# A change to a kernel

A Trainium2 kernel in raw Bass. Each change is traced through the code before it is run; then its result is given, and at the end why.

## The inputs

From the reference program:

~~~python
kernel_name = 'mk_cond_resid_d2_seqx_r8_3fe478'
~~~

The reference program's inputs, by name, type and shape:

~~~text
x: float32 [8, 128, 128]
itok_B_0_8: int32 [8]
itok_B_0_2: int32 [8]
L0_cond_W1: float32 [10, 128, 32]
L0_cond_b1: float32 [10, 32]
L0_cond_W2: float32 [10, 32, 128]
L0_cond_b2: float32 [10, 128]
L0_cond_gamma: float32 [10, 128]
L0_cond_beta: float32 [10, 128]
L1_cond_expert_wi: float32 [4, 128, 512]
L1_cond_expert_wo: float32 [4, 512, 128]
L1_cond_share_wi: float32 [3, 128, 512]
L1_cond_share_wo: float32 [3, 512, 128]
L1_cond_gate_vecs: float32 [3, 4]
L1_cond_gate_w1: float32 [512, 128]
L1_cond_gate_w2: float32 [128, 4]
~~~

## The kernel

This version passes the check below.

~~~python
from contextlib import ExitStack
import concourse.bass as bass
from concourse import mybir
def conditional_residual_mlps(
    nc: bass.Bass,
    x: bass.AP,
    language: bass.AP,
    kind: bass.AP,
    W1: bass.AP,
    b1: bass.AP,
    W2: bass.AP,
    b2: bass.AP,
    gamma: bass.AP,
    beta: bass.AP,
    expert_wi: bass.AP,
    expert_wo: bass.AP,
    share_wi: bass.AP,
    share_wo: bass.AP,
    gate_vecs: bass.AP,
    gate_w1: bass.AP,
    gate_w2: bass.AP,
    out: bass.AP,
):
    f32 = mybir.dt.float32
    f32r = mybir.dt.float32r
    i32 = mybir.dt.int32
    ALU = mybir.AluOpType
    ACT = mybir.ActivationFunctionType
    AX = mybir.AxisListType
    B, S, D = x.shape
    L, _, A = W1.shape
    E, _, F = expert_wi.shape
    SH = share_wi.shape[0]
    T = gate_vecs.shape[0]
    G = SH + 1
    P = 128
    HB = P // A
    NH = B // HB
    HT = HB * S
    FC = F // P
    M = SH + E
    EPS = 1e-5
    assert S == P and D == P and HT == 512 and E == T + 1 and NH == 2 and FC == 4
    ALL, PARTS = None, (0, 1)
    SIZES = (2, 3, 4)
    SLOT_OF = [(par, i) for par in range(2) for i in range(len(SIZES))]
    SLOTS = len(SLOT_OF)
    RUNS = ([("shared", 0, m, ALL) for m in range(SH - 1)]
            + [("slot", k) for k in range(SLOTS)]
            + [("shared", 0, SH - 1, ALL)]
            + [("shared", 1, m, part) for part in PARTS for m in range(SH)])
    SETS, RING = SH + SLOTS, 4
    BUFS = SH + RING
    NQ, NK = 2 * len(SIZES), B + 1
    STEPS = {0: {3: 3, 4: 3, 5: -3, 6: 3}, 1: {0: 1, 2: 1, 3: -2, 4: 4, 5: 1, 6: -2, 7: 1}, 2: {0: 4, 4: -4},
             3: {1: -2, 3: 2, 5: -2, 6: 2, 8: -2}, 4: {3: -2, 4: 2, 6: -2}, 5: {4: -2}}
    UNITS = [(r, c) for r in range(len(RUNS)) for c in range(FC)]
    FIRST_SLOT, END_SLOT = SH - 1, SH - 1 + SLOTS
    LAST = len(RUNS) - 1
    GATE_RUN = LAST - SH
    WARM = 8
    NBUF = 3
    AHEAD = NBUF - 1
    PAIR = 2
    PAIRS = B // PAIR
    GATES = [END_SLOT * FC + 6, (GATE_RUN + 1) * FC + 1]
    BY_POOL = (0, 1)
    MIXTURE_AT = [[(4 + i, i % G, 2 + i // G) for i in range(2 * G)],
                  [(4, 0, HB), (5, 0, HB + 1), (6, 1, HB), (7, 1, HB + 1), (9, 2, HB), (10, 2, HB + 1)]]
    E_AT = {(FIRST_SLOT + 3) * FC + 2 + b: [b] for b in range(B)}
    O_AT = {END_SLOT * FC + 2: [0, 1], END_SLOT * FC + 3: [2, 3], END_SLOT * FC + 4: [4]}
    O_AT.update({END_SLOT * FC + b: [b] for b in range(HB + 1, B)})
    SET_ORDER = [0, 1] + list(range(SH, SETS)) + [2]
    HIGH_AT = {2: [(3, 0)], 3: [(3, 1)], 6: [(4, 0)], 7: [(4, 1)], 9: [(5, 0)], 10: [(5, 1)]}
    for n, w in enumerate(SET_ORDER[5:]):
        HIGH_AT.update({(n + 3) * FC: [(w, 0)], (n + 3) * FC + 2: [(w, 1)]})
    RESULTS = {10: 0, 12: 1}
    ctx = ExitStack()
    with ctx:
        def sb(name, shape, dt=f32):
            return ctx.enter_context(nc.sbuf_tensor(name, shape, dt))
        def sem(name):
            return ctx.enter_context(nc.semaphore(name))
        x_in = sb("x_in", [P, B, D])
        lang_p = sb("lang_p", [P, B], i32)
        kind_p = sb("kind_p", [P, B], i32)
        W1s = sb("W1s", [P, B, A])
        W2z = sb("W2z", [P, PAIRS, PAIR, D])
        b1_l = sb("b1_l", [L, A])
        par_l = sb("par_l", [L, 2, D])
        gv = sb("gv", [P, T, E])
        gw1 = sb("gw1", [P, G, D])
        gw2 = sb("gw2", [P, G])
        w_raw = sb("w_raw", [P, 2, BUFS, F])
        ident = sb("ident", [P, P])
        ones = sb("ones", [P, P])
        lang_no = sb("lang_no", [P, 1])
        one = sb("one", [1, 2])
        lang_f = sb("lang_f", [P, B])
        onehot = sb("onehot", [P, B])
        b1_c = sb("b1_c", [PAIR * A, PAIRS])
        cols_c = sb("cols_c", [P, 2, B])
        warm = sb("warm", [P, HT], mybir.dt.bfloat16)
        xT = sb("xT", [P, B * S])
        ha = sb("ha", [P, PAIRS, S])
        xT_beta = sb("xT_beta", [P, B * S])
        z = sb("z", [P, B, D])
        stats = sb("stats", [P, B, 6])
        mv = sb("mv", [P, B, 2])
        eps = sb("eps", [P, 1])
        deviation = sb("deviation", [P, B])
        rstd = sb("rstd", [P, B])
        x1T = sb("x1T", [P, B * S])
        x1hl = sb("x1hl", [P, B, 2, S], f32r)
        xs = sb("xs", [P, B, 2, S], f32r)
        wh = sb("wh", [P, 2, SETS, F], f32r)
        wl = sb("wl", [P, 2, SETS, F], f32r)
        hh = sb("hh", [P, NBUF, HT], f32r)
        hl = sb("hl", [P, NBUF, HT], f32r)
        mix = sb("mix", [P, G, B * S])
        gq = sb("gq", [P, T, E])
        gm = sb("gm", [P, T])
        gs = sb("gs", [P, T])
        kind_f = sb("kind_f", [P, B])
        seq_no = sb("seq_no", [P, NK])
        key = sb("key", [P, B])
        sq = sb("sq", [P, B, B])
        below = sb("below", [P, 2, B])
        split = sb("split", [P, 2])
        reached = sb("reached", [P, 2, NK])
        steps = sb("steps", [P, 2, NQ, NK])
        taken = sb("taken", [P, 2, NQ, NK])
        N_TAB = B + 2 * NQ
        tab = sb("tab", [P, N_TAB])
        tab_i = sb("tab_i", [P, N_TAB], i32)
        of_type = sb("of_type", [P, T, B])
        picked = sb("picked", [P, 2, T, B])
        w_seq = sb("w_seq", [P, 2, B])
        es = sb("es", [P, 2, B, S])
        gprod = sb("gprod", [P, NH, HB, G])
        gmax = sb("gmax", [P, NH, HB])
        ge = sb("ge", [P, NH, HB, G])
        gsum = sb("gsum", [P, NH, HB])
        grec = sb("grec", [P, NH, HB])
        g = sb("g", [P, NH, HB, G])
        prod = sb("prod", [P, G, S])
        prod2 = sb("prod2", [P, G // 2, S])
        prod1 = sb("prod1", [P, PAIR, S])
        comb = sb("comb", [P, B, S])
        o_sb = sb("o_sb", [P, B, D])
        bank = [ctx.enter_context(nc.psum_tensor(f"bank{n}", [P, 512], f32)) for n in range(8)]
        h_ps = bank[0:NBUF]
        b1_ps = bank[1]
        cols_ps = bank[0]
        acc = bank[3:5]
        xt_ps = [bank[5], bank[3]]
        w1_ps = bank[6]
        y_ps = [bank[7], bank[4], bank[5], bank[7]]
        zt_ps = [bank[1:3], [bank[6], bank[5]]]
        gh_ps = bank[6]
        gl_ps = gh_ps[:, P:]
        last_acc = bank[7]
        t_ps = [bank[5], bank[5], bank[0], bank[1]]
        s_lang, s_kind, s_b1in, s_par, s_gv, s_gate = (
            sem(n) for n in ("s_lang", "s_kind", "s_b1in", "s_par", "s_gv", "s_gate"))
        s_x = [sem(f"s_x_half{h}") for h in range(NH)]
        s_w1 = [sem(f"s_w1_half{h}") for h in range(NH)]
        s_w2 = [sem(f"s_w2_half{h}") for h in range(NH)]
        s_wi = [sem(f"s_wi{w}") for w in range(SETS)]
        s_wo = [sem(f"s_wo{w}") for w in range(SETS)]
        s_ident = sem("s_ident")
        s_gb = sem("s_gb")
        s_ones = sem("s_ones")
        s_langno = sem("s_langno")
        s_zero = sem("s_zero")
        s_onehot = sem("s_onehot")
        s_warm = sem("s_warm")
        s_one = sem("s_one")
        s_cols = sem("s_cols")
        s_colsc = sem("s_colsc")
        s_b1c = sem("s_b1c")
        s_b1p = sem("s_b1p")
        s_xt = sem("s_xt")
        s_xtc = [sem(f"s_xtc_half{h}") for h in range(NH)]
        s_eps = sem("s_eps")
        s_dev = sem("s_dev")
        s_h0 = sem("s_h0")
        s_h0a = sem("s_h0a")
        s_hot = sem("s_hot")
        s_y = sem("s_y")
        s_xb = sem("s_xb")
        s_stat = sem("s_stat")
        s_mv = sem("s_mv")
        s_rstd = sem("s_rstd")
        s_z = sem("s_z")
        s_zt = sem("s_zt")
        s_x1 = sem("s_x1")
        s_x1h = sem("s_x1h")
        s_x1l = sem("s_x1l")
        s_wh = [sem(f"s_wh{w}") for w in range(SETS)]
        s_wl = [sem(f"s_wl{w}") for w in range(SETS)]
        s_mm1 = sem("s_mm1")
        s_hh = sem("s_hh")
        s_hl = sem("s_hl")
        s_mm2 = sem("s_mm2")
        s_out = sem("s_out")
        s_gvq = sem("s_gvq")
        s_gve = sem("s_gve")
        s_seqno = sem("s_seqno")
        s_steps = sem("s_steps")
        s_tab = sem("s_tab")
        s_wseq = sem("s_wseq")
        s_xs = sem("s_xs")
        s_back = sem("s_back")
        s_ec_even = sem("s_ec_even")
        s_ec = sem("s_ec")
        s_ga = sem("s_ga")
        s_gp = sem("s_gp")
        s_gl = sem("s_gl")
        s_gd = sem("s_gd")
        s_ge = sem("s_ge")
        s_g = sem("s_g")
        s_comb = sem("s_comb")
        s_ot = sem("s_ot")
        s_o = sem("s_o")
        s_store = sem("s_store")
        s_part = sem("s_part")
        s_dve = sem("s_dve")
        s_pool = sem("s_pool")
        def half(h):
            return slice(h * HB, (h + 1) * HB)
        def cols(h):
            return slice(h * HT, (h + 1) * HT)
        def seq(b):
            return slice(b * S, (b + 1) * S)
        def pair(n):
            return slice(n * PAIR * S, (n + 1) * PAIR * S)
        def on_all(row):
            return row.rearrange("(a b) -> a b", a=1).to_broadcast([P, B])
        def set_of(r):
            return RUNS[r][2] if RUNS[r][0] == "shared" else r - FIRST_SLOT + SH
        def buf(w):
            return w if w < SH else SH + (w - SH) % RING
        def place(k, what):
            return B + SLOTS * what + k
        def size(k):
            return SIZES[SLOT_OF[k][1]]
        def tokens(row, part):
            if part is ALL:
                return row
            n = S // len(PARTS)
            return row.rearrange("p (s t) -> p s t", t=S)[:, :, part * n:(part + 1) * n]
        def packed(row, r):
            run = RUNS[r]
            if run[0] == "shared":
                return row if run[3] is ALL else row[:, 0:HT // len(PARTS)].rearrange("p (s t) -> p s t", s=HB)
            return row[:, 0:size(run[1]) * S].rearrange("p (s t) -> p s t", t=S)
        def acc_of(r):
            if RUNS[r][0] != "shared":
                return packed(acc[r % 2][:, :], r)
            _, h, m, part = RUNS[r]
            return tokens((last_acc if part is not ALL and m == SH - 1 else acc[r % 2])[:, :], part)
        results = list(RESULTS.values()) + list(range(len(RESULTS), PAIRS))
        block = ctx.enter_context(nc.Block())
        def loaded(engine, name, row, tops):
            regs = [engine.alloc_register(f"{name}{n}") for n in range(len(tops))]
            engine.reg_load(regs, row)
            return [engine.snap(reg, min_val=0, max_val=top) for reg, top in zip(regs, tops)]
        def load_starts(engine):
            engine.wait_ge(s_tab, 1)
            return loaded(engine, "start", tab_i[0:1, place(0, 0):place(SLOTS, 0)], [B - size(k) for k in range(SLOTS)])
        def load_adapters(engine, h, js):
            first, last = h * HB + js[0], h * HB + js[-1]
            langs = loaded(engine, f"lang{first}_", lang_p[0:1, first:last + 1], [L - 1] * len(js))
            for j, lang in zip(js, langs):
                engine.dma_start(W1s[:, h * HB + j, :],
                                 W1[bass.ds(lang, 1), :, :].rearrange("l d a -> (l d) a")).then_inc(s_w1[h], 16)
            engine.wait_ge(s_zero, 1)
            for j, lang in zip(js, langs):
                n, i = divmod(h * HB + j, PAIR)
                engine.dma_start(W2z[A * i:A * i + A, n, i, :],
                                 W2[bass.ds(lang, 1), :, :].rearrange("l a d -> (l a) d")).then_inc(s_w2[h], 16)
        def load_wi(engine, w, src):
            if w >= SH + RING:
                engine.wait_ge(s_wl[w - RING], 2)
            engine.dma_start(w_raw[:, 0, buf(w), :], src).then_inc(s_wi[w], 16)
        def load_wo(engine, w, src):
            engine.dma_start(w_raw[:, 1, buf(w), :].rearrange("p (c d) -> p c d", d=D),
                             src.rearrange("(c p) d -> p c d", p=P)).then_inc(s_wo[w], 16)
        @block.sync
        def _(sp):
            sp.dma_start(lang_p[:, :], on_all(language)).then_inc(s_lang, 16)
            sp.dma_start(x_in[:, half(0), :], x[half(0), :, :].rearrange("b s d -> s b d")).then_inc(s_x[0], 16)
            sp.dma_start(kind_p[:, :], on_all(kind)).then_inc(s_kind, 16)
            sp.dma_start(x_in[:, half(1), :], x[half(1), :, :].rearrange("b s d -> s b d")).then_inc(s_x[1], 16)
            def load_slot(k):
                e = experts[k]
                load_wi(sp, SH + k, expert_wi[bass.ds(e, 1), :, :].rearrange("e d f -> (e d) f"))
                load_wo(sp, SH + k, expert_wo[bass.ds(e, 1), :, :].rearrange("e f d -> (e f) d"))
            sp.wait_ge(s_lang, 16)
            load_adapters(sp, 0, (0, 1))
            load_adapters(sp, 1, range(HB))
            load_wi(sp, 1, share_wi[1, :, :])
            load_wo(sp, 1, share_wo[1, :, :])
            sp.wait_ge(s_tab, 1)
            experts = loaded(sp, "expert", tab_i[0:1, place(0, 1):place(SLOTS, 1)], [E - 1] * SLOTS)
            for k in range(RING):
                load_slot(k)
            ranks = loaded(sp, "rank", tab_i[0:1, 0:B], [B - 1] * B)
            def placed(b):
                return xs[:, :, :, :].bitcast(f32)[:, bass.ds(ranks[b], 1), :, :]
            def given(b):
                return x1hl[:, b:b + 1, :, :].bitcast(f32)
            sp.wait_ge(s_x1h, PAIRS // 2)
            sp.wait_ge(s_x1l, PAIRS // 2)
            for b in range(HB):
                sp.dma_start(placed(b), given(b)).then_inc(s_xs, 16)
            for w in range(SH - 1, SH):
                load_wi(sp, w, share_wi[w, :, :])
                load_wo(sp, w, share_wo[w, :, :])
            sp.dma_start(gw1[:, :, :], gate_w1.rearrange("(i p) d -> p i d", p=P)).then_inc(s_gate, 16)
            sp.dma_start(gw2[:, :], gate_w2).then_inc(s_gate, 16)
            for k in range(RING, SLOTS):
                load_slot(k)
            sp.wait_ge(s_x1h, PAIRS)
            sp.wait_ge(s_x1l, PAIRS)
            for b in range(HB, B):
                sp.dma_start(given(b), placed(b)).then_inc(s_back, 16)
            for i, n in enumerate(results):
                b = slice(n * PAIR, (n + 1) * PAIR)
                sp.wait_ge(s_o, i + 1)
                sp.dma_start(out[b, :, :].rearrange("b s d -> s b d"), o_sb[:, b, :]).then_inc(s_store, 16)
            sp.wait_ge(s_store, 16 * PAIRS)
        @block.gpsimd
        def _(pool):
            chain = [0]
            def link(ins):
                chain[0] += 1
                ins.then_inc(s_pool, 1)
                pool.wait_ge(s_pool, chain[0])
            for k in range(P // A):
                nc.gpsimd.iota(lang_no[A * k:A * k + A, :], pattern=[[0, 1]], base=0, channel_multiplier=1,
                               allow_small_or_imprecise_dtypes=True).then_inc(s_langno, 1)
            pool.wait_ge(s_langno, P // A)
            nc.gpsimd.iota(seq_no[:, :], pattern=[[1, NK]], base=0, channel_multiplier=0,
                           allow_small_or_imprecise_dtypes=True).then_inc(s_seqno, 1)
            link(nc.gpsimd.memset(ident[:, :], 0.0))
            nc.gpsimd.affine_select(out=ident[:, :], in_=ident[:, :], compare_op=ALU.not_equal, fill=1.0,
                                    base=0, pattern=[[-1, P]], channel_multiplier=1).then_inc(s_ident, 1)
            pool.dma_start(par_l[:, 0, :], gamma).then_inc(s_gb, 16)
            pool.dma_start(par_l[:, 1, :], beta).then_inc(s_gb, 16)
            pool.wait_ge(s_zero, 1)
            for i in range(PAIR):
                k = A * (PAIR + i)
                pool.dma_start(W2z[k:k + L, :, i, :], b2.rearrange("l (n d) -> l n d", n=1)
                               .to_broadcast([L, PAIRS, D])).then_inc(s_par, 16)
            pool.dma_start(gv[:, :, :].rearrange("p t e -> p (t e)"),
                           gate_vecs.rearrange("(o t) e -> o (t e)", o=1).to_broadcast([P, T * E])).then_inc(s_gv, 16)
            nc.gpsimd.memset(eps[:, :], EPS).then_inc(s_eps, 1)
            link(nc.gpsimd.memset(steps[:, :, :, :], 0.0))
            for q, at in STEPS.items():
                for k, v in at.items():
                    nc.gpsimd.memset(steps[:, :, q, k:k + 1], float(v)).then_inc(s_steps, 1)
            for par in range(2):
                nc.gpsimd.memset(steps[:, par, len(SIZES):, 0:1], 2.0 + par).then_inc(s_steps, 1)
            def add_beta(h):
                pool.wait_ge(s_colsc, 1)
                pool.wait_ge(s_xtc[h], 1)
                for b in range(h * HB, (h + 1) * HB):
                    nc.gpsimd.tensor_scalar(xT_beta[:, seq(b)], xT[:, seq(b)], cols_c[:, 1, b:b + 1], None,
                                            ALU.add).then_inc(s_xb, 1)
            def weights_low(w, ks=(0, 1)):
                for k in ks:
                    pool.wait_ge(s_wh[w], k + 1)
                    nc.gpsimd.tensor_tensor(wl[:, k, w, :], w_raw[:, k, buf(w), :],
                                            wh[:, k, w, :].bitcast(f32), ALU.subtract).then_inc(s_wl[w], 1)
            def sequence_weights():
                pool.wait_ge(s_tab, 1)
                pool.wait_ge(s_gvq, 2)
                link(nc.gpsimd.tensor_tensor(gq[:, :, :], gq[:, :, :], gm[:, :].unsqueeze(2).to_broadcast([P, T, E]),
                                             ALU.mult))
                for par, ts, e in ((0, slice(0, 1), 0), (0, slice(1, 3), 2), (1, slice(0, 2), 1), (1, slice(2, 3), 3)):
                    n = ts.stop - ts.start
                    link(nc.gpsimd.tensor_tensor(picked[:, par, ts, :], of_type[:, ts, :],
                                                 gq[:, ts, e:e + 1].to_broadcast([P, n, B]), ALU.mult))
                link(nc.gpsimd.tensor_tensor(w_seq[:, :, :], picked[:, :, 0, :], picked[:, :, 1, :], ALU.add))
                nc.gpsimd.tensor_tensor(w_seq[:, :, :], w_seq[:, :, :], picked[:, :, 2, :], ALU.add).then_inc(s_wseq, 1)
            add_beta(0)
            weights_low(0, (0,))
            weights_low(0, (1,))
            add_beta(1)
            weights_low(1)
            for w in SET_ORDER[2:6]:
                weights_low(w)
            sequence_weights()
            for w in SET_ORDER[6:]:
                weights_low(w)
            pool.wait_ge(s_g, 1)
            for b in BY_POOL:
                link(nc.gpsimd.tensor_tensor(prod[:, :, :], mix[:, :, seq(b)],
                                             g[:, 0, b, :].unsqueeze(2).to_broadcast([P, G, S]), ALU.mult))
                link(nc.gpsimd.tensor_tensor(prod2[:, :, :], prod[:, 0:2, :], prod[:, 2:4, :], ALU.add))
                link(nc.gpsimd.tensor_tensor(prod1[:, 0, :], prod2[:, 0, :], prod2[:, 1, :], ALU.add))
                nc.gpsimd.tensor_tensor(comb[:, b, :], prod1[:, 0, :], x1T[:, seq(b)], ALU.add).then_inc(s_part, 1)
            pool.wait_ge(s_g, 2)
            n, b, j = PAIRS - 1, slice(B - PAIR, B), slice(HB - PAIR, HB)
            pool.wait_ge(s_out, LAST - 1)
            link(nc.gpsimd.tensor_tensor(prod[:, :, :].rearrange("p (i b) s -> p i b s", i=2),
                                         mix[:, 0:2, pair(n)].rearrange("p i (b s) -> p i b s", s=S),
                                         g[:, 1, j, 0:2].rearrange("p b i -> p i b").unsqueeze(3)
                                         .to_broadcast([P, 2, PAIR, S]), ALU.mult))
            link(nc.gpsimd.tensor_tensor(prod2[:, :, :], prod[:, 0:2, :], prod[:, 2:4, :], ALU.add))
            link(nc.gpsimd.tensor_tensor(prod1[:, :, :], prod2[:, :, :],
                                         x1T[:, pair(n)].rearrange("p (b s) -> p b s", s=S), ALU.add))
            pool.wait_ge(s_out, LAST)
            link(nc.gpsimd.tensor_tensor(prod[:, 0:2, :], mix[:, 2, pair(n)].rearrange("p (b s) -> p b s", s=S),
                                         g[:, 1, j, 2:3].to_broadcast([P, PAIR, S]), ALU.mult))
            nc.gpsimd.tensor_tensor(comb[:, b, :], prod1[:, :, :], prod[:, 0:2, :], ALU.add).then_inc(s_part, 1)
        @block.scalar
        def _(act):
            act.wait_ge(s_one, 1)
            nc.scalar.activation(one[:, 1:2], one[:, 0:1], ACT.Sqrt)
            act.dma_start(b1_l[:, :], b1).then_inc(s_b1in, 16)
            act.wait_ge(s_lang, 16)
            load_adapters(act, 0, (2, 3))
            load_wi(act, 0, share_wi[0, :, :])
            load_wo(act, 0, share_wo[0, :, :])
            def standard_deviation(n):
                act.wait_ge(s_eps, 1)
                act.wait_ge(s_mv, PAIR * (n + 1))
                b = slice(n * PAIR, (n + 1) * PAIR)
                nc.scalar.activation(deviation[:, b], mv[:, b, 1], ACT.Sqrt, bias=eps[:, :]).then_inc(s_dev, 1)
            def adapter_relu(h):
                act.wait_ge(s_h0, h + 1)
                act.wait_ge(s_b1c, 1)
                for n in (2 * h, 2 * h + 1):
                    nc.scalar.activation(ha[0:PAIR * A, n, :], w1_ps[0:PAIR * A, seq(n)], ACT.Relu,
                                         bias=b1_c[:, n:n + 1]).then_inc(s_h0a, 1)
            def x1_high(n):
                act.wait_ge(s_x1, n + 1)
                if n >= PAIRS // 2:
                    for b in range(n * PAIR, (n + 1) * PAIR):
                        ins = nc.scalar.activation(xs[:, bass.ds(ranks[b], 1), 0, :],
                                                   x1T[:, seq(b)].rearrange("p (a s) -> p a s", a=1), ACT.Copy)
                    ins.then_inc(s_x1h, 1)
                    return
                nc.scalar.activation(x1hl[:, n * PAIR:(n + 1) * PAIR, 0, :],
                                     x1T[:, pair(n)].rearrange("p (b s) -> p b s", s=S), ACT.Copy).then_inc(s_x1h, 1)
            def weights_high(w, k):
                act.wait_ge((s_wi, s_wo)[k][w], 16)
                nc.scalar.activation(wh[:, k, w, :], w_raw[:, k, buf(w), :], ACT.Copy).then_inc(s_wh[w], 1)
            def hidden_high(u):
                act.wait_ge(s_mm1, u + 1)
                if u >= NBUF:
                    act.wait_ge(s_mm2, u - NBUF + 1)
                r = UNITS[u][0]
                nc.scalar.activation(packed(hh[:, u % NBUF, :], r), packed(h_ps[u % NBUF][:, :], r),
                                     ACT.Relu).then_inc(s_hh, 1)
            def shared_output(r):
                _, h, m, part = RUNS[r]
                act.wait_ge(s_mm2, (r + 1) * FC)
                dst, src = tokens(mix[:, 1 + m, cols(h)], part), acc_of(r)
                if r == GATE_RUN:
                    dst, src = dst[:, :, 0], src[:, :, 0]
                nc.scalar.activation(dst, src, ACT.Copy).then_inc(s_out, 1)
            def slot_output(r):
                act.wait_ge(s_mm2, (r + 1) * FC)
                k = RUNS[r][1]
                if SLOT_OF[k][1]:
                    act.wait_ge(s_out, r)
                nc.scalar.activation(es[:, SLOT_OF[k][0], bass.ds(starts[k], size(k)), :], acc_of(r),
                                     ACT.Copy).then_inc(s_out, 1)
            def gate_exp(h):
                act.wait_ge(s_gd, h + 1)
                nc.scalar.activation(ge[:, h, :, :], ge[:, h, :, :], ACT.Exp).then_inc(s_ge, 1)
            def result(n):
                act.wait_ge(s_ot, results.index(n) + 1)
                nc.scalar.activation(o_sb[:, n * PAIR:(n + 1) * PAIR, :].rearrange("p b d -> p (b d)"),
                                     t_ps[n][:, 0:PAIR * S], ACT.Copy).then_inc(s_o, 1)
            def gate_vec_exp():
                act.wait_ge(s_gvq, 1)
                nc.scalar.activation(gq[:, :, :], gq[:, :, :], ACT.Exp).then_inc(s_gve, 1)
            adapter_relu(0)
            act.wait_ge(s_xt, 2)
            nc.scalar.activation(xT[:, cols(1)], xt_ps[1][:, :], ACT.Copy).then_inc(s_xtc[1], 1)
            act.wait_ge(s_tab, 1)
            table = loaded(act, "table", tab_i[0:1, HB:place(SLOTS, 0)],
                           [B - 1] * HB + [B - size(k) for k in range(SLOTS)])
            ranks, starts = dict(zip(range(HB, B), table)), table[HB:]
            standard_deviation(0)
            weights_high(0, 0)
            standard_deviation(1)
            adapter_relu(1)
            weights_high(0, 1)
            x1_high(0)
            x1_high(1)
            for u, (r, c) in enumerate(UNITS):
                hidden_high(u)
                if u == 0:
                    standard_deviation(2)
                    standard_deviation(3)
                if u < 2:
                    weights_high(1, u)
                if u in (3, 4):
                    x1_high(u - 1)
                if u == 8:
                    gate_vec_exp()
                for w, k in HIGH_AT.get(u, ()):
                    weights_high(w, k)
                if r and c == (2 if r <= FIRST_SLOT else 1):
                    if RUNS[r - 1][0] == "shared":
                        shared_output(r - 1)
                    else:
                        slot_output(r - 1)
                for h in range(NH):
                    if u == GATES[h] + 3:
                        gate_exp(h)
                if u - AHEAD - GATES[0] in RESULTS:
                    result(RESULTS[u - AHEAD - GATES[0]])
            result(2)
        @block.vector
        def _(dve):
            chain = [0]
            def link(ins):
                chain[0] += 1
                ins.then_inc(s_dve, 1)
                dve.wait_ge(s_dve, chain[0])
            nc.vector.memset(warm[:, :], 0.0).then_inc(s_warm, 1)
            nc.vector.memset(one[:, 0:1], 1.0).then_inc(s_one, 1)
            nc.vector.memset(W2z[:, :, :, :], 0.0).then_inc(s_zero, 1)
            nc.vector.memset(ones[:, :], 1.0).then_inc(s_ones, 1)
            dve.wait_ge(s_lang, 16)
            link(nc.vector.tensor_copy(lang_f[:, :], lang_p[:, :]))
            dve.wait_ge(s_langno, P // A)
            nc.vector.tensor_scalar(onehot[:, :], lang_f[:, :], lang_no[:, :], None, ALU.is_equal).then_inc(s_onehot, 1)
            dve.wait_ge(s_onehot, 1)
            for i in range(PAIR):
                rows = slice(A * (PAIR + i), A * (PAIR + i) + A)
                nc.vector.tensor_copy(ha[rows, :, :], onehot[rows, i:B:PAIR].unsqueeze(2)
                                      .to_broadcast([A, PAIRS, S])).then_inc(s_hot, 1)
            def tt(dst, a, b, op):
                link(nc.vector.tensor_tensor(dst, a, b, op))
            def stt(dst, a, scalar, b, op0, op1):
                link(nc.vector.scalar_tensor_tensor(out=dst, in0=a, scalar=scalar, in1=b, op0=op0, op1=op1))
            def total(dst, src):
                link(nc.vector.tensor_reduce(dst, src, AX.X, ALU.add))
            def one_seq(row):
                return row.rearrange("p (a s) -> p a s", a=1)
            def across(v, n):
                return v.unsqueeze(1).to_broadcast([P, n, v.shape[1]])
            def down(v, n):
                return v.unsqueeze(2).to_broadcast([P, v.shape[1], n])
            def sort_by_type():
                dve.wait_ge(s_kind, 16)
                dve.wait_ge(s_seqno, 1)
                no_b = seq_no[:, 0:B]
                link(nc.vector.tensor_copy(kind_f[:, :], kind_p[:, :]))
                tt(below[:, :, :], across(kind_f[:, :], 2), down(seq_no[:, 1:3], B), ALU.is_lt)
                total(split[:, :], below[:, :, :])
                tt(of_type[:, :, :], across(kind_f[:, :], T), down(seq_no[:, 0:T], B), ALU.is_equal)
                tt(reached[:, :, :], down(split[:, :], NK), across(seq_no[:, :], 2), ALU.is_ge)
                stt(key[:, :], kind_f[:, :], float(B), no_b, ALU.mult, ALU.add)
                tt(sq[:, :, :], across(key[:, :], B), down(key[:, :], B), ALU.is_lt)
                total(tab[:, 0:B], sq[:, :, :])
            def window_tables():
                dve.wait_ge(s_steps, sum(len(at) for at in STEPS.values()) + 2)
                tt(taken[:, :, :, :], steps[:, :, :, :], reached[:, :, :].unsqueeze(2).to_broadcast([P, 2, NQ, NK]),
                   ALU.mult)
                total(tab[:, B:].rearrange("p (w s i) -> p s w i", w=2, s=2),
                      taken[:, :, :, :].rearrange("p s (w i) k -> p s w i k", w=2))
                nc.vector.tensor_copy(tab_i[:, :], tab[:, :]).then_inc(s_tab, 1)
            def gate_vec_shift():
                dve.wait_ge(s_gv, 16)
                link(nc.vector.tensor_scalar(gv[:, :, :], gv[:, :, :], 10.0, None, ALU.mult))
                link(nc.vector.tensor_reduce(gm[:, :], gv[:, :, :], AX.X, ALU.max))
                nc.vector.tensor_tensor(gq[:, :, :], gv[:, :, :], gm[:, :].unsqueeze(2).to_broadcast([P, T, E]),
                                        ALU.subtract).then_inc(s_gvq, 1)
            def gate_vec_sum():
                dve.wait_ge(s_gve, 1)
                link(nc.vector.tensor_reduce(gs[:, :], gq[:, :, :], AX.X, ALU.add))
                nc.vector.reciprocal(gm[:, :], gs[:, :]).then_inc(s_gvq, 1)
            def load_ranks(lo, hi):
                dve.wait_ge(s_tab, 1)
                return dict(zip(range(lo, hi), loaded(dve, f"rank{lo}_", tab_i[0:1, lo:hi], [B - 1] * (hi - lo))))
            def norm_stats(n):
                dve.wait_ge(s_y, n + 1)
                for b in range(n * PAIR, (n + 1) * PAIR):
                    nc.vector.bn_stats(stats[:, b, :], y_ps[n][:, seq(b % PAIR)]).then_inc(s_stat, 1)
                for b in range(n * PAIR, (n + 1) * PAIR):
                    dve.wait_ge(s_stat, b + 1)
                    nc.vector.bn_aggr(mv[:, b, :], stats[:, b, :]).then_inc(s_mv, 1)
            def norm_apply(n):
                dve.wait_ge(s_dev, n + 1)
                both = slice(n * PAIR, (n + 1) * PAIR)
                nc.vector.reciprocal(rstd[:, both], deviation[:, both]).then_inc(s_rstd, 1)
                dve.wait_ge(s_rstd, n + 1)
                for b in range(n * PAIR, (n + 1) * PAIR):
                    dve.wait_ge(s_mv, b + 1)
                    nc.vector.tensor_scalar(z[:, b, :], y_ps[n][:, seq(b % PAIR)], mv[:, b, 0:1], rstd[:, b:b + 1],
                                            ALU.subtract, ALU.mult).then_inc(s_z, 1)
            def x1_transposed(n):
                h, k = divmod(n, 2)
                dve.wait_ge(s_zt, n + 1)
                dve.wait_ge(s_xb, PAIR * (n + 1))
                for i in range(PAIR):
                    b = n * PAIR + i
                    ins = nc.vector.scalar_tensor_tensor(out=x1T[:, seq(b)], in0=zt_ps[h][k][:, seq(i)],
                                                         scalar=cols_c[:, 0, b:b + 1], in1=xT_beta[:, seq(b)],
                                                         op0=ALU.mult, op1=ALU.add)
                ins.then_inc(s_x1, 1)
            def x1_low(n):
                dve.wait_ge(s_x1h, n + 1)
                if n >= PAIRS // 2:
                    for b in range(n * PAIR, (n + 1) * PAIR):
                        place_b = bass.ds(ranks[b], 1)
                        ins = nc.vector.tensor_tensor(xs[:, place_b, 1, :], one_seq(x1T[:, seq(b)]),
                                                      xs[:, place_b, 0, :].bitcast(f32), ALU.subtract)
                    ins.then_inc(s_x1l, 1)
                    return
                b = slice(n * PAIR, (n + 1) * PAIR)
                nc.vector.tensor_tensor(x1hl[:, b, 1, :], x1T[:, pair(n)].rearrange("p (b s) -> p b s", s=S),
                                        x1hl[:, b, 0, :].bitcast(f32), ALU.subtract).then_inc(s_x1l, 1)
            def hidden_low(u):
                dve.wait_ge(s_hh, u + 1)
                r = UNITS[u][0]
                nc.vector.scalar_tensor_tensor(out=packed(hl[:, u % NBUF, :], r),
                                               in0=packed(h_ps[u % NBUF][:, :], r), scalar=0.0,
                                               in1=packed(hh[:, u % NBUF, :].bitcast(f32), r), op0=ALU.max,
                                               op1=ALU.subtract).then_inc(s_hl, 1)
            def even_part(b):
                dve.wait_ge(s_out, FIRST_SLOT + len(SIZES))
                dve.wait_ge(s_wseq, 1)
                nc.vector.tensor_scalar(one_seq(mix[:, 0, seq(b)]), es[:, 0, bass.ds(ranks[b], 1), :],
                                        w_seq[:, 0, b:b + 1], None, ALU.mult).then_inc(s_ec_even, 1)
            def odd_part(b):
                dve.wait_ge(s_out, END_SLOT)
                dve.wait_ge(s_ec_even, b + 1)
                nc.vector.scalar_tensor_tensor(out=one_seq(mix[:, 0, seq(b)]), in0=es[:, 1, bass.ds(ranks[b], 1), :],
                                               scalar=w_seq[:, 1, b:b + 1], in1=one_seq(mix[:, 0, seq(b)]),
                                               op0=ALU.mult, op1=ALU.add).then_inc(s_ec, 1)
            def gate_products(h):
                dve.wait_ge(s_ga, h + 1)
                nc.vector.scalar_tensor_tensor(out=gprod[:, h, :, :],
                                               in0=gh_ps[:, 0:HB].unsqueeze(2).to_broadcast([P, HB, G]), scalar=0.0,
                                               in1=gw2[:, :].unsqueeze(1).to_broadcast([P, HB, G]), op0=ALU.max,
                                               op1=ALU.mult).then_inc(s_gp, 1)
            def gate_shift(h):
                dve.wait_ge(s_gl, h + 1)
                logits = gl_ps[:, 0:HB * G].rearrange("p (b g) -> p b g", g=G)
                link(nc.vector.tensor_reduce(gmax[:, h, :], logits, AX.X, ALU.max))
                nc.vector.tensor_tensor(ge[:, h, :, :], logits, gmax[:, h, :].unsqueeze(2).to_broadcast([P, HB, G]),
                                        ALU.subtract).then_inc(s_gd, 1)
            def gate_weights(h):
                dve.wait_ge(s_ge, h + 1)
                link(nc.vector.tensor_reduce(gsum[:, h, :], ge[:, h, :, :], AX.X, ALU.add))
                link(nc.vector.reciprocal(grec[:, h, :], gsum[:, h, :]))
                nc.vector.tensor_tensor(g[:, h, :, :], ge[:, h, :, :], grec[:, h, :].unsqueeze(2).to_broadcast([P, HB, G]),
                                        ALU.mult).then_inc(s_g, 1)
                dve.wait_ge(s_g, h + 1)
            done = {}
            def mixture_term(i, b):
                if b in done:
                    dve.wait_ge(s_dve, done[b])
                if i == 0:
                    dve.wait_ge(s_ec, b + 1)
                h, j = divmod(b, HB)
                ins = nc.vector.scalar_tensor_tensor(
                    out=comb[:, b, :], in0=mix[:, i, seq(b)] if h == 0 or i < G - 1 else last_acc[:, seq(j)],
                    scalar=g[:, h, j, i:i + 1], in1=comb[:, b, :] if i else x1T[:, seq(b)],
                    op0=ALU.mult, op1=ALU.add)
                if i == G - 1:
                    ins.then_inc(s_comb, 1)
                else:
                    chain[0] += 1
                    ins.then_inc(s_dve, 1)
                    done[b] = chain[0]
            dve.wait_ge(s_xt, 1)
            nc.vector.tensor_copy(xT[:, cols(0)], xt_ps[0][:, :]).then_inc(s_xtc[0], 1)
            dve.wait_ge(s_b1p, 1)
            nc.vector.tensor_copy(b1_c[:, :], b1_ps[0:PAIR * A, 0:PAIRS]).then_inc(s_b1c, 1)
            sort_by_type()
            window_tables()
            dve.wait_ge(s_cols, 1)
            nc.vector.tensor_copy(cols_c[:, :, :].rearrange("p n b -> p (n b)"), cols_ps[:, 0:2 * B]).then_inc(s_colsc, 1)
            norm_stats(0)
            norm_stats(1)
            norm_apply(0)
            norm_apply(1)
            dve.wait_ge(s_colsc, 1)
            x1_transposed(0)
            x1_transposed(1)
            x1_low(0)
            x1_low(1)
            norm_stats(2)
            norm_stats(3)
            for u, (r, c) in enumerate(UNITS):
                hidden_low(u)
                if u in (0, 1):
                    norm_apply(u + 2)
                if u in (2, 3):
                    x1_transposed(u)
                if u == 4:
                    ranks = load_ranks(HB, B)
                if u == 5:
                    x1_low(2)
                    x1_low(3)
                if u == 7:
                    gate_vec_shift()
                if u == 10:
                    gate_vec_sum()
                if u == 14:
                    ranks.update(load_ranks(0, HB))
                for b in E_AT.get(u, ()):
                    even_part(b)
                for b in O_AT.get(u, ()):
                    odd_part(b)
                for h in range(NH):
                    if u == GATES[h] + 2:
                        gate_products(h)
                        gate_shift(h)
                    if u == GATES[h] + 3:
                        gate_weights(h)
                    for at, i, b in MIXTURE_AT[h]:
                        if u == GATES[h] + at:
                            if h and i and b == HB:
                                dve.wait_ge(s_out, LAST - 2 + i)
                            mixture_term(i, b)
            dve.wait_ge(s_mm2, len(UNITS))
            for b in range(HB, B):
                if b == B - PAIR:
                    dve.wait_ge(s_part, len(BY_POOL) + 1)
                mixture_term(G - 1, b)
            dve.wait_ge(s_ot, PAIRS)
            dve.wait_ge(s_o, PAIRS - 1)
            nc.vector.tensor_copy(o_sb[:, B - PAIR:B, :].rearrange("p b d -> p (b d)"),
                                  t_ps[PAIRS - 1][:, 0:PAIR * S]).then_inc(s_o, 1)
        @block.tensor
        def _(pe):
            def transpose_x(h):
                pe.wait_ge(s_x[h], 16)
                for j in range(HB):
                    mm = nc.tensor.transpose(xt_ps[h][:, seq(j)], x_in[:, h * HB + j, :], ident[:, :])
                mm.then_inc(s_xt, 1)
            def adapter_in(h):
                pe.wait_ge(s_xtc[h], 1)
                pe.wait_ge(s_w1[h], 16 * HB)
                if h:
                    pe.wait_ge(s_h0a, PAIR)
                for j in range(HB):
                    n, i = divmod(h * HB + j, PAIR)
                    mm = nc.tensor.matmul(w1_ps[A * i:A * i + A, seq(n)], W1s[:, h * HB + j, :], xT[:, seq(h * HB + j)],
                                          start=True, stop=True, skip_group_check=True)
                mm.then_inc(s_h0, 1)
            def adapter_bias():
                for i in range(PAIR):
                    mm = nc.tensor.matmul(b1_ps[A * i:A * i + A, 0:PAIRS], b1_l[:, :], onehot[0:L, i:B:PAIR],
                                          start=True, stop=True, skip_group_check=True)
                mm.then_inc(s_b1p, 1)
            def residual(n):
                if n == 2:
                    pe.wait_ge(s_xtc[0], 1)
                if n == 3:
                    pe.wait_ge(s_z, PAIR)
                nc.tensor.matmul(y_ps[n][:, pair(0)], ident[:, :], x_in[:, n * PAIR:(n + 1) * PAIR, :], start=True,
                                 stop=False, skip_group_check=True)
            def adapter_out(h):
                pe.wait_ge(s_w2[h], 16 * HB)
                if h == 0:
                    pe.wait_ge(s_par, 16 * PAIR)
                    pe.wait_ge(s_hot, PAIR)
                for n in (2 * h, 2 * h + 1):
                    pe.wait_ge(s_h0a, n + 1)
                    nc.tensor.matmul(y_ps[n][:, pair(0)], ha[:, n, :], W2z[:, n, :, :],
                                     start=False, stop=True, skip_group_check=True).then_inc(s_y, 1)
            def transpose_z(n):
                h, k = divmod(n, 2)
                pe.wait_ge(s_z, PAIR * (n + 1))
                if n == 2:
                    pe.wait_ge(s_h0a, PAIRS)
                for i in range(PAIR):
                    mm = nc.tensor.transpose(zt_ps[h][k][:, seq(i)], z[:, n * PAIR + i, :], ident[:, :])
                mm.then_inc(s_zt, 1)
            def first_product(u):
                r, c = UNITS[u]
                run, w = RUNS[r], set_of(r)
                if c == 0 and r <= END_SLOT:
                    pe.wait_ge(s_wh[w], 1)
                    pe.wait_ge(s_wl[w], 1)
                if run == ("slot", 0) and c == 0:
                    pe.wait_ge(s_xs, 16 * HB)
                    pe.wait_ge(s_x1h, PAIRS)
                    pe.wait_ge(s_x1l, PAIRS)
                if run == ("shared", 1, 0, PARTS[0]) and c == 0:
                    pe.wait_ge(s_back, 16 * HB)
                if u >= NBUF:
                    pe.wait_ge(s_hl, u - NBUF + 1)
                dst, chunk = packed(h_ps[u % NBUF][:, :], r), slice(c * P, (c + 1) * P)
                if run[0] == "slot":
                    high, low = (xs[:, bass.ds(starts[run[1]], size(run[1])), i, :] for i in range(2))
                else:
                    n = S // len(PARTS)
                    part = slice(0, S) if run[3] is ALL else slice(run[3] * n, (run[3] + 1) * n)
                    high, low = (x1hl[:, half(run[1]), i, part] for i in range(2))
                nc.tensor.matmul(dst, wh[:, 0, w, chunk], high, start=True, stop=False)
                nc.tensor.matmul(dst, wl[:, 0, w, chunk], high, start=False, stop=False)
                nc.tensor.matmul(dst, wh[:, 0, w, chunk], low, start=False, stop=True).then_inc(s_mm1, 1)
            def opening_products():
                w = set_of(0)
                pe.wait_ge(s_wh[w], 1)
                pe.wait_ge(s_wl[w], 1)
                for n in range(PAIRS // 2):
                    pe.wait_ge(s_x1h, n + 1)
                    high, low = (x1hl[:, n * PAIR:(n + 1) * PAIR, i, :] for i in range(2))
                    def with_high(u):
                        dst, chunk = h_ps[u][:, pair(n)], slice(u * P, (u + 1) * P)
                        nc.tensor.matmul(dst, wh[:, 0, w, chunk], high, start=True, stop=False, skip_group_check=True)
                        nc.tensor.matmul(dst, wl[:, 0, w, chunk], high, start=False, stop=False, skip_group_check=True)
                    def with_low(u):
                        return nc.tensor.matmul(h_ps[u][:, pair(n)], wh[:, 0, w, u * P:(u + 1) * P], low, start=False,
                                                stop=True, skip_group_check=True)
                    with_high(0)
                    if n == 0:
                        with_high(1)
                        pe.wait_ge(s_x1l, 1)
                        with_low(0)
                        with_low(1)
                    else:
                        pe.wait_ge(s_x1l, 2)
                        with_low(0).then_inc(s_mm1, 1)
                        with_high(1)
                        with_low(1).then_inc(s_mm1, 1)
            def second_product(u):
                r, c = UNITS[u]
                w, dst, chunk = set_of(r), acc_of(r), slice(c * P, (c + 1) * P)
                hi, lo = (packed(v[:, u % NBUF, :], r) for v in (hh, hl))
                if c == 0 and r <= END_SLOT:
                    pe.wait_ge(s_wh[w], 2)
                    pe.wait_ge(s_wl[w], 2)
                pe.wait_ge(s_hh, u + 1)
                if c == 0 and r >= 2:
                    pe.wait_ge(s_out, r - 1)
                nc.tensor.matmul(dst, wh[:, 1, w, chunk], hi, start=(c == 0), stop=False)
                nc.tensor.matmul(dst, wl[:, 1, w, chunk], hi, start=False, stop=False)
                pe.wait_ge(s_hl, u + 1)
                nc.tensor.matmul(dst, wh[:, 1, w, chunk], lo, start=False, stop=(c == FC - 1)).then_inc(s_mm2, 1)
            def gate_hidden(h):
                for i in range(G):
                    mm = nc.tensor.matmul(gh_ps[:, 0:HB], gw1[:, i, :], mix[:, i, cols(h)][:, 0:HT:S],
                                          start=(i == 0), stop=(i == G - 1))
                mm.then_inc(s_ga, 1)
            def gate_logits(h):
                pe.wait_ge(s_gp, h + 1)
                nc.tensor.matmul(gl_ps[:, 0:HB * G], ones[:, :], gprod[:, h, :, :].rearrange("p b g -> p (b g)"),
                                 start=True, stop=True).then_inc(s_gl, 1)
            def transpose_result(n):
                if n < PAIRS // 2 and results.index(n):
                    pe.wait_ge(s_o, results.index(n))
                for i in range(PAIR):
                    b, dst = n * PAIR + i, t_ps[n][:, seq(i)]
                    if b in BY_POOL:
                        pe.wait_ge(s_part, BY_POOL.index(b) + 1)
                    else:
                        pe.wait_ge(s_comb, b + 1 - len(BY_POOL))
                    mm = nc.tensor.transpose(dst, comb[:, b, :], ident[:, :])
                mm.then_inc(s_ot, 1)
            def raise_clock():
                for _ in range(WARM):
                    nc.tensor.matmul(acc[1][:, :], warm[:, 0:P], warm[:, :], start=True, stop=True)
            pe.wait_ge(s_warm, 1)
            raise_clock()
            pe.wait_ge(s_ident, 1)
            transpose_x(0)
            pe.wait_ge(s_onehot, 1)
            pe.wait_ge(s_b1in, 16)
            adapter_bias()
            residual(0)
            residual(1)
            pe.wait_ge(s_gb, 32)
            for n in range(2):
                mm = nc.tensor.matmul(cols_ps[:, n * B:(n + 1) * B], par_l[:, n, :], onehot[0:L, :],
                                      start=True, stop=True)
            mm.then_inc(s_cols, 1)
            adapter_in(0)
            transpose_x(1)
            adapter_out(0)
            residual(2)
            starts = load_starts(pe)
            adapter_in(1)
            transpose_z(0)
            residual(3)
            transpose_z(1)
            adapter_out(1)
            opening_products()
            for u, (r, c) in enumerate(UNITS):
                if u + AHEAD < len(UNITS):
                    first_product(u + AHEAD)
                for h in range(NH):
                    if u == GATES[h] + 1:
                        gate_logits(h)
                second_product(u)
                if u in (1, 2):
                    transpose_z(u + 1)
                for h in range(NH):
                    if u == GATES[h]:
                        pe.wait_ge(s_out, (END_SLOT + 1, GATE_RUN + 1)[h])
                        pe.wait_ge(s_ec, HB * (h + 1))
                        if h == 0:
                            pe.wait_ge(s_gate, 32)
                            pe.wait_ge(s_ones, 1)
                        gate_hidden(h)
                if u - GATES[0] in RESULTS:
                    transpose_result(RESULTS[u - GATES[0]])
            for n in range(PAIRS // 2, PAIRS):
                transpose_result(n)
_INS = ['x', 'itok_B_0_8', 'itok_B_0_2', 'L0_cond_W1', 'L0_cond_b1', 'L0_cond_W2', 'L0_cond_b2', 'L0_cond_gamma',
        'L0_cond_beta', 'L1_cond_expert_wi', 'L1_cond_expert_wo', 'L1_cond_share_wi', 'L1_cond_share_wo',
        'L1_cond_gate_vecs', 'L1_cond_gate_w1', 'L1_cond_gate_w2']
def kernel(**inputs):
    import numpy as _np
    import concourse.bacc as _bacc
    from concourse import mybir as _mybir
    from concourse.bass_utils import run_bass_kernel_spmd as _run
    nc = _bacc.Bacc("TRN2", target_bir_lowering=False, num_devices=1)
    arrays, args = {}, []
    for name in _INS:
        a = _np.ascontiguousarray(inputs[name])
        arrays[f"in_{name}_dram"] = a
        args.append(nc.dram_tensor(f"in_{name}_dram", a.shape, _mybir.dt.from_np(a.dtype), kind="ExternalInput").ap())
    shape = inputs['x'].shape
    args.append(nc.dram_tensor("out_0_dram", shape, _mybir.dt.from_np(_np.dtype('float32')),
                               kind="ExternalOutput").ap())
    conditional_residual_mlps(nc, *args)
    r = _run(nc, [arrays], core_ids=[0])
    return r.results[0]["out_0_dram"]
~~~

## The check

Each version is built for the chip and then run in the instruction-level simulator with its race detector on. The run must end, and the outputs must be finite and agree with the reference within bounds. A version can fail by a data race, a semaphore race, a deadlock, NaN or inf, wrong values, a read of memory that it has not written, or a refusal by the build. The simulator fills memory that was never written with NaN and refuses most reads of bytes that still belong to an earlier tile.

## Change 1, to the kernel above

~~~diff
--- before.py
+++ after.py
@@ -225,6 +225,7 @@
         s_o = sem("s_o")
         s_store = sem("s_store")
         s_part = sem("s_part")
+        s_early = sem("s_early")
         s_dve = sem("s_dve")
         s_pool = sem("s_pool")
         def half(h):
@@ -410,6 +411,7 @@
                                          g[:, 1, j, 0:2].rearrange("p b i -> p i b").unsqueeze(3)
                                          .to_broadcast([P, 2, PAIR, S]), ALU.mult))
             link(nc.gpsimd.tensor_tensor(prod2[:, :, :], prod[:, 0:2, :], prod[:, 2:4, :], ALU.add))
+            pool.wait_ge(s_early, PAIR)
             link(nc.gpsimd.tensor_tensor(prod1[:, :, :], prod2[:, :, :],
                                          x1T[:, pair(n)].rearrange("p (b s) -> p b s", s=S), ALU.add))
             pool.wait_ge(s_out, LAST)
@@ -674,6 +676,17 @@
                     chain[0] += 1
                     ins.then_inc(s_dve, 1)
                     done[b] = chain[0]
+            def last_term(b, part, into):
+                n = S // len(PARTS)
+                ts = slice(part * n, part * n + n)
+                return nc.vector.scalar_tensor_tensor(
+                    out=into[:, ts], in0=last_acc[:, seq(b - HB)][:, ts], scalar=g[:, 1, b - HB, G - 1:G],
+                    in1=into[:, ts], op0=ALU.mult, op1=ALU.add)
+            def early_into_comb(b):
+                dve.wait_ge(s_dve, done[b])
+                chain[0] += 1
+                last_term(b, 0, comb[:, b, :]).then_inc(s_dve, 1)
+                done[b] = chain[0]
             dve.wait_ge(s_xt, 1)
             nc.vector.tensor_copy(xT[:, cols(0)], xt_ps[0][:, :]).then_inc(s_xtc[0], 1)
             dve.wait_ge(s_b1p, 1)
@@ -720,6 +733,13 @@
                         gate_shift(h)
                     if u == GATES[h] + 3:
                         gate_weights(h)
+                    if h and u == GATES[h] + 3:
+                        dve.wait_ge(s_mm2, (GATE_RUN + 1) * FC)
+                        for b in range(B - PAIR, B):
+                            last_term(b, 0, x1T[:, seq(b)]).then_inc(s_early, 1)
+                    if h and u == GATES[h] + 8:
+                        for b in range(HB, B - PAIR):
+                            early_into_comb(b)
                     for at, i, b in MIXTURE_AT[h]:
                         if u == GATES[h] + at:
                             if h and i and b == HB:
@@ -729,7 +749,9 @@
             for b in range(HB, B):
                 if b == B - PAIR:
                     dve.wait_ge(s_part, len(BY_POOL) + 1)
-                mixture_term(G - 1, b)
+                if b in done:
+                    dve.wait_ge(s_dve, done[b])
+                last_term(b, 1, comb[:, b, :]).then_inc(s_comb, 1)
             dve.wait_ge(s_ot, PAIRS)
             dve.wait_ge(s_o, PAIRS - 1)
             nc.vector.tensor_copy(o_sb[:, B - PAIR:B, :].rearrange("p b d -> p (b d)"),
~~~

### Trace

1. The hunks, in order.
- A new semaphore `s_early` is added.
- Pool waits `s_early >= PAIR` before the link that adds `x1T[:, pair(3)]` into `prod1`.
- Two DVE helpers are new. `last_term(b, part, into)` reads one 64-token half of `last_acc` (bank 7), `g[:, 1, b-HB, 3:4]` and `into`, and writes `into`. `early_into_comb(b)` does this with part 0 and `comb[:, b, :]`, on the `s_dve` chain.
- In the DVE loop, at `GATES[1] + 3`, part 0 goes into `x1T` for b = 6, 7. At `GATES[1] + 8`, part 0 goes into `comb` for b = 4, 5.
- The DVE tail now adds part 1 only, into `comb` for b = 4..7, and increments `s_comb`.

2. Constants. The input shapes and the asserts give B=8, S=D=128, HB=4, A=32, T=3, E=4. Pool's `prod` halves and `for w in range(SH - 1, SH)` fit SH=3, G=4. RUNS are: r=0,1 shared; 2..7 slots; 8 shared; 9,10,11 half 1 part 0 with m=0,1,2; 12,13,14 half 1 part 1. LAST=14, GATE_RUN=11, and there are 60 units. GATES = [38, 49]. The new places are therefore u=52 and u=57.

3. Which bank holds the last expert? `acc_of` gives `last_acc` for m=2 with a part: r=11 writes tokens 0..63 of each sequence in bank 7, and r=14 writes tokens 64..127 of the same bank. r=12 uses `acc[0]` (bank 3) and r=13 uses `acc[1]` (bank 4). PE therefore writes bank 7 in units 44..47 and again in units 56..59.

4. Is the u=52 read complete data? `dve.wait_ge(s_mm2, (GATE_RUN + 1) * FC)` is 48, which unit 47 reaches. `g[:, 1]` is written by `gate_weights(1)` at the same u, just before, and that function ends in `dve.wait_ge(s_g, h + 1)`. Both operands are ready.

5. Does the u=52 read meet another user of bank 7? ACT's `shared_output(11)` reads column 0 at u=49 (r=12, c=1), and `hidden_low(52)` waits `s_hh >= 53`, whose increment is issued later on ACT's strict FIFO. `gate_weights(1)` also waits for `s_ge` from the exp at u=52. PE's next write to bank 7 is `second_product(56)`, preceded by `first_product(58)` with `s_hl >= 56`. That count comes from `hidden_low(55)`, three iterations after the u=52 reads on the FIFO DVE queue. Closed on both sides.

6. Does the write into `x1T` for b=6, 7 hurt a reader? Earlier readers are `x1_high(3)` on ACT at u=4 and `x1_low(3)` at u=5, both long before through the `s_hh` chain. `MIXTURE_AT[1]` names only b = 4 and 5. The remaining reader is Pool's `prod1` link, now behind `pool.wait_ge(s_early, PAIR)`; exactly two increments exist. The DVE does not wait for Pool's last part until after the loop, so no cycle forms. Closed.

7. Arithmetic for b=6, 7. Pool's comb becomes x1T (with part 0 of term 3 added) plus terms 0, 1 and 2. The tail adds term 3 on tokens 64..127. Each half receives the term once. The tail waits `s_part >= 3` before b=6, and `if b in done` skips 6 and 7. Correct.

8. Arithmetic for b=4, 5. Terms 0 fall at u=53, 54; terms 1 at u=55, 56; terms 2 at u=58, 59. At u=57 `done[4]` and `done[5]` exist, so the early addition waits for them and sets new counts. `mixture_term(2, 4)` at u=58 then waits for the new `done[4]`. The tail waits for the last count. Addition order changes rounding only. Chain numbering stays in issue order. Tail increments of `s_comb` are still four for half 1. Values are right if the reads return right data.

9. Operand legality. `last_term` has one PSUM input, one SBUF input, an SBUF pointer scalar and an SBUF output, fp32 throughout and all starting at partition 0. The slice `[:, seq(j)][:, ts]` is a plain 64-column view. The Trainium skill's PSUM page permits at most one PSUM tensor input to VectorE. Fine.

10. Who uses bank 7 during u=57? DVE issues `hidden_low(57)`, which waits `s_hh >= 58` and increments `s_hl` to 58, then `early_into_comb(4)` and `(5)`. Their only wait is `s_dve >= done[b]`, a DVE-only count. PE in iteration 57 runs `first_product(59)`, then `second_product(57)`: the `hi` matmuls into bank 7 after `s_hh >= 58`, then `pe.wait_ge(s_hl, u + 1)` = 58 and the `lo` matmul into bank 7. Nothing tells DVE that this matmul is done, and nothing makes it wait for the DVE reads, since `s_hl` = 58 is raised by the instruction before them.

11. Can a later wait order them? `second_product(58)` waits `s_hl >= 59`, from `hidden_low(58)` after the reads, which protects its own `lo` matmul and the matmuls after it, but none before it. Its `hi` matmuls wait `s_hh >= 59`, and ACT's `hidden_high(58)` depends on `s_mm1 >= 59` and `s_mm2 >= 56`, not on the reads at u=57. So the `lo` matmul of unit 57 and the `hi` matmuls of unit 58 all remain unordered against `early_into_comb(4)` and `(5)`.

12. Do the disjoint tokens save it? Bytes of tokens 0..63 and 64..127 differ, and `start=True` at unit 56 clears only bits, so the stored data survive. But the Trainium skill's PSUM page says a TensorE write and a VectorE read on one bank and quadrant at once are a collision, disjoint columns included, and asks for guarding by bank. The operands span all 128 partitions, hence all quadrants. The old kernel respects this: `adapter_in(1)` waits `s_h0a >= PAIR` although it writes other columns of `w1_ps` than ACT reads, and all bank 7 terms stood after `dve.wait_ge(s_mm2, len(UNITS))`.

13. Tail and remaining places. `last_term(b, 1, ...)` reads bank 7 after `s_mm2 >= 60`, with PE then writing banks 0, 1 and 5 by `t_ps`. No conflict. One more semaphore leaves the total under the 256 on the core, of which some are reserved.

14. Weighing. No deadlock, stale operand or wrong sum was found. The single fault is at u=57: DVE reads of bank 7 beside PE writes of r=14 into the same bank, with the release of the `lo` matmul coming from the instruction directly in front of the reads, so overlap is nearly built in. The forecast is a PSUM bank conflict. The doubt is only whether disjoint columns of one bank are reported.

Verdict before the run: it fails with a data race (chance of passing: 14 in 100).

### Result

The version failed with a data race.

~~~text
PsumBankConflict: PSUM bank conflict (core 0): DVE READ(bank7) and the earlier PE WRITE(bank7) both use PSUM bank 7, partitions 0-31, and nothing orders them: the earlier instruction is PE instruction #412 and engine DVE is only synchronized with PE instructions through #403.
Prior Instruction I-2102 :  PE Matmult wait:S[s_hl]>=57 out=[dt.float32@bank7_set+64:[[512, 128], [128, 4], [1, 64]]] in=[dt.float32r@hl_set+1024:[[1536, 128], [1, 256]], dt.float32r@wh_set+5632:[[9216, 128], [1, 128]]] start_tensor_calc=False stop_tensor_calc=False tile_size=(128, 128) tile_position=(0, 0)  update:S[s_mm2]++1
Current Instruction I-1313 : DVE TensorScalarPtr wait:S[s_dve]>=29 out=[dt.float32@comb_set+512:[[1024, 128], [1, 64]]] in=[dt.float32@bank7_set:[[512, 128], [1, 64]], dt.float32@g_set+19:[[32, 128], [1, 1]], dt.float32@comb_set+512:[[1024, 128], [1, 64]]] op0=AluOpType.mult reverse0=False op1=AluOpType.add reverse1=False apply_transpose=False is_tensor_scalar_addr=False is_scalar_tensor_tensor=True is_tensor_tensor_scan=False negate_second_output=False  update:S[s_dve]++1
~~~

## Trying a fix

Steps 10, 11 and 14 found this bank 7 fault at u=57. `comb_set+512` is b=4; `s_hl>=57` marks unit 56's `lo` matmul, #412, one unit before theirs. The reads must precede `hidden_low(55)`, which releases `first_product(58)`, and follow both first terms: the end of u=54.

~~~diff
--- before.py
+++ after.py
@@ -738,7 +738,4 @@
                         for b in range(B - PAIR, B):
                             last_term(b, 0, x1T[:, seq(b)]).then_inc(s_early, 1)
-                    if h and u == GATES[h] + 8:
-                        for b in range(HB, B - PAIR):
-                            early_into_comb(b)
                     for at, i, b in MIXTURE_AT[h]:
                         if u == GATES[h] + at:
@@ -746,4 +743,7 @@
                                 dve.wait_ge(s_out, LAST - 2 + i)
                             mixture_term(i, b)
+                    if h and u == GATES[h] + 5:
+                        for b in range(HB, B - PAIR):
+                            early_into_comb(b)
             dve.wait_ge(s_mm2, len(UNITS))
             for b in range(HB, B):
~~~

PE writes bank 7 in unit 56 only after `first_product(58)` has waited for `s_hl >= 56`, now raised behind the reads. The data of unit 47 are covered by the wait for 48 at u=52. Placed after the mixture loop, the block finds `done[4]` and `done[5]`, and later terms wait for the renewed counts. The remaining risk is a second fault hidden in the `x1T` path or the tail; none is visible. Chance of passing: 91 in 100.

The patched version passed the check.

The patched version was not run on a chip. The run confirms that the fault is cured and that the check finds no second one behind it. The early halves for b=4, 5 stay, and no wait is added; only their place moves, to before `hidden_low(55)`. "The reads must precede `hidden_low(55)`" is too strong: a PE wait before unit 56 on a count raised by later reads would also serve.

## Why change 1 failed

For two engines, the Trainium skill's PSUM page makes bank and quadrant the unit, not the address. Before the change, `dve.wait_ge(s_mm2, len(UNITS))` stood between PE's last write to bank 7 and each DVE read of `last_acc` there. A chip could be harmed as well (not run there): the page describes `PSUM_COLLISION` with status 1004 and mostly wrong read data, disjoint columns included.

The trace in hindsight. The forecast was right. Steps 10 to 12 decided it: the u=57 reads wait only on `s_dve`, and the bank is the unit. They named the `lo` matmul of unit 57 and the `hi` matmuls of unit 58. Those are unordered too, but the message names the `lo` matmul of unit 56, which the trace left out although DVE had no wait covering it.

Step 13 is false in "PE then writing banks 0, 1 and 5 by `t_ps`": the tail runs `transpose_result(2)` and `(3)`, banks 0 and 1 only; bank 5 is written at u=48 and u=50.

The first result settles the doubt of step 14: disjoint columns of one bank are reported. The patched version's pass agrees with steps 4 and 5: between unit 47 and unit 56, bank 7 can be read.

To carry over. When a PSUM read is moved ahead of the wait on all matmuls, find for every matmul into that bank, on a 32-partition quadrant that the read touches and those already issued included, the wait that orders it before or after the read. Different columns of the bank do not excuse a missing one.
